# A change to a kernel

A Trainium2 kernel in raw Bass. Each change is traced through the code before it is run; then its result is given, and at the end why.

## The inputs

From the reference program:

~~~python
kernel_name = 'mk_flamingo_gated_d1_seqx_r2_4cf26c'
~~~

The reference program's inputs, by name, type and shape:

~~~text
x: float32 [8, 512, 512]
ctx_1024: float32 [8, 512, 512]
mask_BxS2_bf0: bool [8, 512]
g_xattn: float32 [1]
g_ffn: float32 [1]
L0_xattn_Wq: float32 [512, 512]
L0_xattn_bq: float32 [512]
L0_xattn_Wk: float32 [512, 512]
L0_xattn_bk: float32 [512]
L0_xattn_Wv: float32 [512, 512]
L0_xattn_bv: float32 [512]
L0_xattn_Wo: float32 [512, 512]
L0_xattn_bo: float32 [512]
L0_xattn_rel_bias: float32 [16, 127]
L0_ffn_w_ln1: float32 [512]
L0_ffn_Wq: float32 [512, 1024]
L0_ffn_Wkva: float32 [512, 96]
L0_ffn_Wkvb: float32 [64, 512]
L0_ffn_Wo: float32 [1024, 512]
L0_ffn_w_ln2: float32 [512]
L0_ffn_Wgate: float32 [512, 8]
L0_ffn_expert_bias: float32 [8]
L0_ffn_Wg: float32 [8, 512, 256]
L0_ffn_Wu: float32 [8, 512, 256]
L0_ffn_Wd: float32 [8, 256, 512]
L0_ffn_sWg: float32 [1, 512, 256]
L0_ffn_sWu: float32 [1, 512, 256]
L0_ffn_sWd: float32 [1, 256, 512]
~~~

## The kernel

This version passes the check below. Parts that the changes do not touch are left out, as marked.

~~~python
import itertools
from contextlib import ExitStack
import numpy as np
import concourse.bass as bass
from concourse import mybir
F32 = mybir.dt.float32
F16 = mybir.dt.float16
BF16 = mybir.dt.bfloat16
U8 = mybir.dt.uint8
I32 = mybir.dt.int32
ALU = mybir.AluOpType
ACT = mybir.ActivationFunctionType
AX_X = mybir.AxisListType.X
P = 128
B = 8
S = 512
D = 512
NT = S // P
NK = D // P
H = 16
DH = 32
# ... lines 22 to 24 left out
R = 64
E = 8
I = 256
NI = I // P
EPS = 1e-5
WS = 256.0
# ... lines 31 to 45 left out
def pass_a(nc, x, ctxt, maskb, g_gate, wq, bq, wk, bk, wv, bv, wo, bo, strips, bands, far, side_rows, ident, x1, mask_rows,
           qk_rows, sems):
    with ExitStack() as ctx:
        def sb(name, shape, dt=F32):
            return ctx.enter_context(nc.sbuf_tensor("a_" + name, shape, dt))
        used = []
        def sem(name):
            used.append(sems.enter_context(nc.semaphore("a_" + name)))
            return used[-1]
# ... lines 55 to 63 left out
        xn = sb("xn", [P, 2, D])
# ... lines 65 to 77 left out
        ones_f = sb("ones_f", [P, DH])
        b_hi, b_lo = bias[0:1], bias[DH:DH + 1]
        idn = sb("idn", [P, P])
# ... lines 81 to 104 left out
        w_loaded = [sem(f"w_loaded{i}") for i in range(2)]
        w_free, w_split = sem("w_free"), sem("w_split")
        b_loaded, b_zeroed, b_split = sem("b_loaded"), sem("b_zeroed"), sem("b_split")
        const_loaded, ones_set, power_set, idn_loaded = sem("const_loaded"), sem("ones_set"), sem("power_set"), sem("idn_loaded")
# ... lines 109 to 113 left out
        x_loaded = [sem(f"x_loaded{i}") for i in range(2)]
# ... lines 115 to 122 left out
        job_done, hi_done, left_dve, left_act = sem("job_done"), sem("hi_done"), sem("left_dve"), sem("left_act")
# ... lines 124 to 133 left out
        CT, XT, Q, K, V, SP, O, M = "ct", "xt", "q", "k", "v", "spread", "o", "m"
        G3 = NG - 1
        def run(first, n=4):
# ... lines 137 to 151 left out
        def pieces(kind, j):
# ... lines 153 to 166 left out
        def before(kind, b, count=lambda j: True):
# ... lines 168 to 173 left out
        def upto(kind, b, job, count=lambda j: True):
            r = done_order[kind]
            return before(kind, b, count) + sum(count(j) for j in r[:r.index(job) + 1])
# ... lines 177 to 200 left out
        SPLITS, LOW_SPLITS = (3, 16, 22, 34), (4, 18, 24, 36)
# ... lines 202 to 207 left out
        def sync(sp):
# ... lines 209 to 216 left out
            def stack(of, g, part):
# ... lines 218 to 223 left out
                if part:
                    rows = mask_rows.rearrange("(b h) n -> b h n", h=H)
# ... lines 226 to 385 left out
        def scalar(act):
            def split(n):
                act.wait_ge(w_loaded[n % 2], 16 * (n // 2 + 1))
                nc.scalar.activation(w_hi[n][:].rearrange("p k n -> p (k n)"), stage[:, n % 2, :], ACT.Copy,
                                     scale=WS).then_inc(w_free, 1)
# ... lines 391 to 469 left out
        def vector(dve):
            def split(n):
                dve.wait_ge(w_free, n + 1)
                nc.vector.scalar_tensor_tensor(out=w_lo[n][:].rearrange("p k n -> p (k n)"), in0=stage[:, n % 2, :],
                                               scalar=WS, in1=w_hi[n][:].rearrange("p k n -> p (k n)"),
                                               op0=ALU.mult, op1=ALU.subtract).then_inc(w_split, 1)
            def evict(kind, b, job):
# ... lines 477 to 499 left out
                if m in (CT, XT):
                    hi, lo = (ct_hi, ct_lo) if m == CT else (xt_hi, xt_lo)
                    c = slice(n * P, (n + 1) * P)
                    hi, lo, src, scale = hi[:, :, c], lo[:, :, c], src.rearrange("p (k q) -> p k q", q=P), 1.0
                else:
                    slot = 2 * (n % 2) + (m == K)
                    hi, lo, scale = qk_hi[:, slot, :], qk_lo[:, slot, :], (q_scale if m == Q else 1.0 / WS)
# ... lines 507 to 563 left out
        def tensor(pe):
# ... lines 565 to 623 left out
            def fill(kind, b, step, spreads):
# ... lines 625 to 690 left out
def pass_b(nc, x1, w_norm, wq, wkva, wkvb, wo, cos_sin, causal, later, side_rows, ident, z1, zero_row, qk_rows, first_pass, sems):
    with ExitStack() as ctx:
        def sb(name, shape, dt=F32):
            return ctx.enter_context(nc.sbuf_tensor("b_" + name, shape, dt))
        def sem(name):
            return sems.enter_context(nc.semaphore("b_" + name))
# ... lines 697 to 706 left out
        wb_hi = sb("wb_hi", [P, D], F16)
        wb_lo = sb("wb_lo", [P, D], F16)
        idn = sb("idn", [P, P])
        rot = sb("rot", [P, 4, S])
        tri = sb("tri", [P, STRIP])
        later_keys = sb("later_keys", [P, P])
        far = sb("far", [P, P], BF16)
        hidden = sb("hidden", [P, P], BF16)
        wn = sb("wn", [P, 2, NK])
        ones_f = sb("ones_f", [P, DH])
# ... lines 717 to 720 left out
        zero = sb("zero", [1, P])
        xn = sb("xn", [P, NT, D])
# ... lines 723 to 725 left out
        rc = sb("rc", [P, S])
        rs = sb("rs", [P, S])
        lat_hi = sb("lat_hi", [P, S], F16)
        lat_lo = sb("lat_lo", [P, S], F16)
# ... lines 730 to 747 left out
        rden = sb("rden", [P, S // DH])
        m_row = sb("m_row", [NT * HG, 2, P], F16)
        low = sb("low", [P, 2, NT * HG])
        stage = [ht_hi[:].rearrange("p k n -> p (k n)").bitcast(F32), ht_lo[:].rearrange("p k n -> p (k n)").bitcast(F32)
                 ] + [sums[:].rearrange("p t n -> p (t n)")] * 3
        w_loaded = [sem(f"w_loaded{i}") for i in range(2)]
        w_free, w_split, const_loaded, const_set, padded = (sem("w_free"), sem("w_split"), sem("const_loaded"), sem("const_set"),
                                                            sem("padded"))
        norm_loaded, norm_scaled, sides_stored, far_set = (sem("norm_loaded"), sem("norm_scaled"), sem("sides_stored"),
                                                           sem("far_set"))
        x_loaded, stats_done, mv_done, small_done, h_ready = (sem("x_loaded"), sem("stats_done"), sem("mv_done"),
                                                              sem("small_done"), sem("h_ready"))
        sums_loaded, z_ready = sem("sums_loaded"), sem("z_ready")
        job_done, hi_done, left_dve, left_act = sem("job_done"), sem("hi_done"), sem("left_dve"), sem("left_act")
# ... lines 762 to 767 left out
        zero_set, zeroed = sem("zero_set"), sem("zeroed")
# ... lines 769 to 783 left out
        HT, LAT, K, V, QN, QR, SP, O, M = "ht", "lat", "k", "v", "qn", "qr", "spread", "o", "m"
        G3 = NG - 1
        def run(first, n=4):
# ... lines 787 to 796 left out
        pieces = {j: at for j, at, _ in plan}
# ... lines 798 to 805 left out
        names = [j for j, _, _ in plan]
        ahead = [j for j in names if j[0] in (HT, LAT, V) or j[0] in (K, QN, QR) and j[1] < G3]
        behind = [j for j in names if j[0] == O or j == (SP, G3)]
        present = {"first": ahead, "zero": [j for j in names if j not in behind], "steady": names,
                   "last": [j for j in names if j not in ahead], "end": behind}
        done_order = {kind: sorted(js, key=lambda j: (pieces[j][-1], names.index(j))) for kind, js in present.items()}
        split_kinds = (HT, LAT, K, QN, QR)
        on_act = (V, M)
# ... lines 814 to 820 stand in the diff
            if kind == "steady":
                return size["first"] + size["zero"] + size["steady"] * (b - 1)
            return size["first"] + size["zero"] + size["steady"] * ROUNDS + (size["last"] if kind == "end" else 0)
        def before(kind, b, count=lambda j: True):
            return sized(kind, b, {k: sum(count(j) for j in r) for k, r in done_order.items()})
        def upto(kind, b, job, count=lambda j: True):
            r = done_order[kind]
            return before(kind, b, count) + sum(count(j) for j in r[:r.index(job) + 1])
        h_taken = {k: sum(done_order[k].index((HT, NT - 1)) < done_order[k].index(j) for j in done_order[k])
                   for k in ("first", "zero", "steady")}
# ... lines 831 to 867 left out
        loads = [(wa_hi[:], wa_lo[:], wkva.rearrange("(k p) n -> p k n", p=P), P, NK, R + DH),
                 (wb_hi[0:R, :], wb_lo[0:R, :], wkvb, R, 1, D),
# ... lines 870 to 876 stand in the diff
            return a.rearrange("p (k n) -> p k n", k=k) if len(src.shape) == 3 else a
# ... lines 878 to 889 stand in the diff
                    sp.dma_start(qk_rows[bass.ds(of * NG + g, 1), kind, half].rearrange("a p n -> p (a n)"), src[half][:]).then_inc(kept, 16)
            def rows(stack, row, of, g, kind, half):
                sp.dma_start(stack[row * DH:(row + 1) * DH, g * HG:(g + 1) * HG, :],
                             qk_rows[bass.ds(of * NG + g, 1), kind, half].rearrange("a (h p) n -> p (a h) n", p=DH)).then_inc(stacked[g], 16)
            def stack(kind, b, g):
                of = batch_of(b, g)
                first, second = ((QN, qn_hi, qn_lo, 1, qn_kept), (K, kn_hi, kn_lo, 0, kn_kept))[::1 if g in (1, G3) else -1]
                for m, hi, lo, slot, kept in (first, second):
                    sp.wait_ge(left_dve, upto(kind, b, (m, g), by_dve))
                    sp.nop(nofuse=True)
# ... lines 900 to 903 left out
                for to, row, src in ((k_stack[0], 1, kr_hi), (k_stack[1], 0, kr_hi), (k_stack[1], 2, kr_lo)):
                    sp.dma_start(to[row * DH:(row + 1) * DH, g * HG:(g + 1) * HG, :],
                                 src[KR, :].unsqueeze(1).broadcast_to([DH, HG, S])).then_inc(stacked[g], 16)
# ... lines 907 to 912 left out
                for to, row, half in ((q_stack[0], 0, 0), (q_stack[0], 2, 1), (q_stack[1], 1, 0)):
                    rows(to, row, of, g, 1, half)
            def rotated_rows(of, g, turned):
                sp.wait_ge(rot_lo, turned)
                sp.nop(nofuse=True)
                keep((qr_hi, qr_lo), of, g, 2, qr_kept)
                sp.wait_ge(qr_kept, of * (32 * NG) + 32 * (g + 1))
                sp.nop(nofuse=True)
                for to, row, half in ((q_stack[0], 1, 0), (q_stack[1], 0, 1), (q_stack[1], 2, 0)):
                    rows(to, row, of, g, 2, half)
            def weights(n):
                src = loads[n][2]
                if n >= 3:
                    sp.wait_ge(w_split, splits_before[n])
                sp.dma_start(staged(n), src).then_inc(w_loaded[n % 2], 16)
# ... lines 928 to 934 stand in the diff
                    sp.dma_start(xn[:], x1[bass.ds((b + 1) * 1, 1), :, :].rearrange("a (t p) n -> p (a t) n", p=P)).then_inc(x_loaded, 16)
                if kind == "first":
                    sp.dma_start(wn[:, 0, :], w_norm).then_inc(norm_loaded, 16)
# ... lines 938 to 940 left out
                    for dst, src in ((idn[:], ident), (rot[:], cos_sin), (tri[:], causal), (later_keys[:], later)):
                        sp.dma_start(dst, src).then_inc(const_loaded, 16)
# ... lines 943 to 946 left out
                    yield
                    rotated_rows(b + 1, 0, turns_upto(kind, b, 0))
# ... lines 949 to 954 stand in the diff
                if kind in ("zero", "steady", "last"):
                    rotated_rows(b, G3 - 1, before_turns(kind, b))
                    stack(kind, b, G3)
                    rotated_rows(b, G3, turns_upto(kind, b, G3))
                if kind == "last":
                    yield
                if kind in ("steady", "last", "end"):
                    for t in range(NT):
                        sp.wait_ge(left_dve, upto(kind, b, (O, t), by_dve))
                        sp.nop(nofuse=True)
                        sp.dma_start(z1[bass.ds((b - 1) * 1, 1), t * P:(t + 1) * P, :].rearrange("a p n -> p (a n)"),
                                     sums[:, t, :]).then_inc(z1_stored, 16)
                for g in range(G3 if kind in ("zero", "steady") else 0):
                    stack(kind, b, g)
                    if g < G3 - 1:
                        rotated_rows(batch_of(b, g), g, turns_upto(kind, b, g))
                    if g == 0:
# ... lines 972 to 977 stand in the diff
                sp.dma_start(sums[:], x1[bass.ds(b * 1, 1), :, :].rearrange("a (t p) n -> p (a t) n", p=P)).then_inc(sums_loaded, 16)
            sp.sem_inc(z1_stored, 16)
            yield from over(body)
            sp.wait_ge(z1_stored, 64 * B + 16)
            sp.nop(nofuse=True)
            sp.wait_ge(zeroed, 16)
        def gpsimd(pool):
# ... lines 985 to 1014 left out
            def rotate(kind, b, r, low_part):
                hi, lo = (kr_hi, kr_lo) if r == "k" else (qr_hi, qr_lo)
                if not low_part:
                    pool.wait_ge(rot_sin, turns_upto(kind, b, r))
                    nc.gpsimd.tensor_tensor(rc[:], rc[:], rs[:], ALU.add).then_inc(rot_sum, 1)
                    return
                pool.wait_ge(rot_hi, turns_upto(kind, b, r))
                nc.gpsimd.tensor_tensor(lo[:], rc[:], hi[:], ALU.subtract).then_inc(rot_lo, 1)
            def body(kind, b, u):
# ... lines 1024 to 1028 left out
                for step in range(STEPS):
# ... lines 1030 to 1039 left out
                        else:
                            pool.wait_ge(pooled, b * (NG * (GS - HG)) + adds(n - HG))
                        nc.gpsimd.tensor_tensor(sums_of, sums_of, probs(n), ALU.add).then_inc(pooled, 1)
# ... lines 1043 to 1051 stand in the diff
                    if (SP, g) in present[kind]:
                        groups = b * NG + (g if g < G3 else -1)
                        if off == 10:
# ... lines 1055 to 1062 left out
            nc.gpsimd.memset(zero[:], 0.0).then_inc(zero_set, 1)
            pool.wait_ge(const_set, 1)
            yield from over(body)
        def scalar(act):
# ... lines 1067 to 1070 left out
            def swap_pairs(kind, b, r, begin, end):
# ... lines 1072 to 1074 left out
                for i in range(2):
                    act.dma_start(rs[begin + i:end:2, :], qu[begin + 1 - i:end:2, :]).then_inc(swapped, 16)
            def evict(kind, b, u, job):
# ... lines 1078 to 1080 left out
                act.wait_ge(job_done, upto(kind, b, job))
                src, scale = bank_of(kind, job)[:], 1.0 / WS
                if m == V:
                    nc.scalar.activation(v[:, 1 - u, n, :], src, ACT.Copy, scale=scale).then_inc(left_act, 1)
                    return
                if m == M:
                    if kind != "zero" or n >= 2:
                        act.wait_ge(m_stacked[(n - 2) % NG], 16 * (b + (1 if n >= 2 else 0)))
                    nc.scalar.activation(m_row[:, n % 2, :], src[0:NT * HG, 0:P], ACT.Copy).then_inc(left_act, 1)
                    return
                if m == HT:
                    out, src, scale = ht_hi[:, :, n * P:(n + 1) * P], src.rearrange("p (k q) -> p k q", q=P), 1.0
                elif m == LAT:
                    swap_done(kind, b, "k")
                    nc.scalar.activation(qu[KR, :], src[KR], ACT.Copy, scale=scale).then_inc(kr_raw, 1)
# ... lines 1096 to 1099 left out
                elif m == QN:
                    reuse(act, kind, b, n, qn_kept)
                    out, scale = qn_hi[:], scale_nope
# ... lines 1103 to 1105 left out
                nc.scalar.activation(out, src, ACT.Copy, scale=scale).then_inc(hi_done, 1)
# ... lines 1107 to 1112 left out
            def rotated(kind, b, r):
                if r == "k":
                    if kind != "first":
                        act.wait_ge(stacked[G3], b * STK + STK)
# ... lines 1117 to 1121 left out
                nc.scalar.activation(out, src, ACT.Copy).then_inc(rot_hi, 1)
            def body(kind, b, u):
                if kind == "zero":
                    act.wait_ge(w_split, splits_before[-1])
                if kind == "steady" and b == 1:
                    act.sem_inc(past_first, 1)
                for step in range(STEPS):
# ... lines 1129 to 1133 left out
                    if has_unit(kind, n):
                        g, r = n // GS, n % GS
                        act.wait_ge(scored, b * UNITS + n + 1)
                        if r == 0 and not (kind == "zero" and g < 2):
                            act.wait_ge(job_done, upto(kind, b, (SP, (g - 2) % NG)) if g else before(kind, b))
# ... lines 1139 to 1152 left out
                    if kind in ("first", "zero", "steady") and READY <= step < READY + NT:
                        t = step - READY
                        act.wait_ge(small_done, (b + 1) * NS + NS)
                        nc.scalar.activation(xn[:, t, :], xn[:, t, :], ACT.Identity, scale=small[:, 1 - u, 7, t:t + 1],
                                             bias=small[:, 1 - u, 8, t:t + 1]).then_inc(h_ready, 1)
                    if kind in ("zero", "steady", "last") and RESIDUAL <= step < RESIDUAL + NT:
                        t = step - RESIDUAL
# ... lines 1160 to 1169 stand in the diff
                    if (SP, g) in present[kind]:
                        groups = b * NG + (g if g < G3 else -1)
                        if off == 9:
# ... lines 1173 to 1175 left out
                            nc.scalar.activation(o_un[:], out_bank[:], ACT.Copy).then_inc(vacated, 1)
                        if off == 12:
                            act.wait_ge(normed, groups + 1)
                            if g == 0 and kind in ("steady", "last"):
# ... lines 1180 to 1195 stand in the diff
                m, n = job
                if by_act(job):
                    return
                src, scale = bank_of(kind, job)[:], 1.0 / WS
                if is_split(job):
                    dve.wait_ge(hi_done, upto(kind, b, job, is_split))
                    if m in (LAT, QR):
# ... lines 1203 to 1206 left out
                        nc.vector.tensor_tensor(rc[part, :], src[part], rot[part, table, :], ALU.mult).then_inc(left_dve if m == QR else kr_cos, 1)
                        if m == QR:
                            return
                    if m == HT:
                        c = slice(n * P, (n + 1) * P)
                        hi, lo, src, scale = ht_hi[:, :, c], ht_lo[:, :, c], src.rearrange("p (k q) -> p k q", q=P), 1.0
                    elif m == LAT:
                        hi, lo, src = lat_hi[0:R + DH, :], lat_lo[0:R + DH, :], src[0:R + DH]
                    elif m == K:
                        hi, lo = kn_hi[:], kn_lo[:]
                    else:
                        hi, lo, scale = qn_hi[:], qn_lo[:], scale_nope
# ... lines 1219 to 1221 left out
                dve.wait_ge(job_done, upto(kind, b, job))
# ... lines 1223 to 1236 left out
            def times_sine(kind, b, r):
# ... lines 1238 to 1243 left out
                nc.vector.tensor_tensor(rs[part, :], rs[part, :], rot[part, table, :], ALU.mult).then_inc(rot_sin, 1)
            def moments(b, t):
                dve.wait_ge(x_loaded, (b + 1) * 16 + 16)
                if t == 0 and not (isinstance(b, int) and b < 0):
                    dve.wait_ge(small_done, (b + 1) * NS)
                nc.vector.bn_stats(stats[:, t, :], xn[:, t, :]).then_inc(stats_done, 1)
# ... lines 1250 to 1258 stand in the diff
            def body(kind, b, u):
                if kind == "steady" and b == 1:
                    dve.sem_inc(past_first, 1)
                for step in range(STEPS):
                    if kind == "first" and step == HANDED:
                        dve.wait_ge(first_pass.left_dve, first_pass.upto((O, NT - 1)))
                    if has_max(kind, step):
# ... lines 1266 to 1269 left out
                        dve.nop(nofuse=True)
                        nc.vector.tensor_tensor_reduce(out=max_bank[step % 2][:, 0:w], in0=max_bank[step % 2][:, 0:w],
                                                       in1=tri[:, at:at + w], scale=-1.0, scalar=3e38,
                                                       op0=ALU.add, op1=ALU.min,
# ... lines 1274 to 1295 stand in the diff
            def free(kind, b, job):
                mine = [j for j in names if j in present[kind] and place(kind, j) == place(kind, job)]
                prior = [j for j in mine if pieces[j][0] < pieces[job][0]]
                if prior:
                    last = max(prior, key=lambda j: pieces[j][-1])
                    assert pieces[last][-1] < pieces[job][0], (last, job)
# ... lines 1302 to 1312 left out
            def job_piece(kind, b, job, k):
# ... lines 1314 to 1320 left out
                elif m in (LAT, QN, QR):
                    if m == LAT and k == 0:
                        pe.wait_ge(left_dve, upto(kind, b, (HT, NT - 1), by_dve))
                    if kind == "first" and k == 0:
                        pe.wait_ge(w_split, splits_before[1 if m == LAT else 4])
# ... lines 1326 to 1329 left out
                elif m in (K, V):
                    if kind == "first":
                        pe.wait_ge(w_split, splits_before[2])
# ... lines 1333 to 1336 left out
                elif m == SP:
                    pe.wait_ge(pooled, b * (NG * (GS - HG)) + (n if n < G3 else -1) * (GS - HG) + (GS - HG))
# ... lines 1339 to 1347 left out
                if m not in long_kinds or k == NK - 1:
                    last.then_inc(job_done, 1)
            def fill(kind, b, step, spreads):
                for job in names:
                    if job not in present[kind] or (job[0] == SP) != spreads:
                        continue
                    for k, at in enumerate(pieces[job]):
                        if at == step:
                            if k == 0:
# ... lines 1357 to 1359 left out
                                if job[0] in (LAT, K, V):
                                    pe.nop(nofuse=True)
                            job_piece(kind, b, job, k)
            def body(kind, b, u):
                if kind == "zero":
                    pe.wait_ge(w_split, splits_before[-1])
                if kind == "steady" and b == 1:
                    pe.sem_inc(past_first, 1)
# ... lines 1368 to 1373 stand in the diff
                        g = n // GS % NG
                        h = g * HG + hh
# ... lines 1376 to 1403 left out
                    if has_unit(kind, n) and n % HG == HG - 1 and (beside or n % GS != GS - 1):
# ... lines 1405 to 1413 left out
                            last = mm(out_bank[hh * DH:(hh + 1) * DH, j * P:], v[:, slot, j, c:c + DH], probs(n - HG + 1 + hh),
                                      start=(j == 0), stop=(j == NT - 1), tile_position=(0, hh * DH))
# ... lines 1416 to 1424 stand in the diff
            eng.wait_ge(summed, (B - 1) * (UNITS // HG))
            eng.wait_ge(stacked[G3], B * STK)
# ... lines 1427 to 1429 left out
        done.idn, done.inputs_used, done.all_used = idn, inputs_used, all_used
# ... lines 1431 to 1435 left out
        self.left_dve, self.upto = left_dve, upto
def run_all(nc, one, two, three):
    joined, next_joined = B * UNITS + JOIN, B * UNITS + NEXT_JOIN
    def chained(second, third):
        for at, _ in enumerate(second):
# ... lines 1441 to 1446 left out
        for at, _ in enumerate(first):
            if at >= joined:
                next(later)
        for _ in later:
            pass
    with nc.Block() as block:
        @block.sync
        def _(sp):
# ... lines 1455 to 1462 left out
        def _(pool):
            merged(one.gpsimd(pool), two.gpsimd(pool), three.gpsimd(pool))
        @block.scalar
        def _(act):
            merged(one.scalar(act), two.scalar(act), three.scalar(act))
        @block.vector
        def _(dve):
            merged(one.vector(dve), two.vector(dve), three.vector(dve))
        @block.tensor
        def _(pe):
# ... lines 1473 to 1483 left out
def pass_c(nc, z_all, g_gate, w_norm, w_route, b_route, wg, wu, wd, swg, swu, swd, earlier, starts, landed, before_e, tokens,
           token_ids, slots, blank_rows, table, out, prior, sems):
    with ExitStack() as ctx:
        def sb(name, shape, dt=F32):
            return ctx.enter_context(nc.sbuf_tensor("c_" + name, shape, dt))
        def sem(name):
            return sems.enter_context(nc.semaphore("c_" + name))
# ... lines 1491 to 1502 left out
        xn = sb("xn", [P, NT, D])
        own_gu_hi = sb("own_gu_hi", [P, NK, 2 * I], F16)
        own_gu_lo = sb("own_gu_lo", [P, NK, 2 * I], F16)
        wn = sb("wn", [P, 2, NK])
# ... lines 1507 to 1528 left out
        idn = prior.idn
# ... lines 1530 to 1559 left out
        padded = sb("padded", [P, E])
# ... lines 1561 to 1576 left out
        const_loaded, const_set, r_loaded, gate_ready, wn_scaled = (sem("const_loaded"), sem("const_set"), sem("r_loaded"),
# ... lines 1578 to 1582 left out
        turned, xt_hi_done, xt_lo_done, up_done, tanhed, half_done, hidden, h_hi_done, h_lo_done, downed, out_done = (
            sem(n) for n in ("turned", "xt_hi_done", "xt_lo_done", "up_done", "tanhed", "half_done", "hidden", "h_hi_done",
# ... lines 1585 to 1622 left out
        def sync(sp):
# ... lines 1624 to 1631 left out
            def up_weights(e):
                if e:
                    sp.wait_ge(w_split, PARTS * (e - 1) + NK)
                for part, src in enumerate((swg[0], swu[0]) if e == 0 else (wg[e - 1], wu[e - 1])):
                    sp.dma_start(gu_stage[:, :, part * I:(part + 1) * I], src.rearrange("(k p) n -> p k n", p=P)).then_inc(gu_loaded, 16)
            def down_weights(e):
                if e:
                    sp.wait_ge(w_split, PARTS * e)
                sp.dma_start(d_stage[:], (swd[0] if e == 0 else wd[e - 1]).rearrange("(k p) n -> p k n", p=P)).then_inc(d_loaded, 16)
            prior.inputs_used(sp)
            for dst, src in ((wn[:, 0, :], w_norm), (br[:], b_route.rearrange("(a n) -> a n", a=1).broadcast_to([P, E])),
                             (gate[:, 0:1], g_gate.rearrange("(a n) -> a n", a=1).broadcast_to([P, 1])), (before_p[:], earlier),
                             (tok[:], tokens), (tok_ids[:], token_ids), (slot[:], slots), (start_row[:], starts), (land_at[:], landed), (before_x[:], before_e)):
                sp.dma_start(dst, src).then_inc(const_loaded, 16)
            load_z(0)
            sp.dma_start(r_stage[:], w_route.rearrange("(k p) n -> p k n", p=P)).then_inc(r_loaded, 16)
            up_weights(0)
            down_weights(0)
# ... lines 1650 to 1663 stand in the diff
                    sp.dma_start(table[0:E * CAP, :].rearrange("(e r) f -> r e f", e=E)[0:P], blank[:]).then_inc(blanked, 16)
                if b and b + 3 < B:
                    load_z(b + 3)
# ... lines 1667 to 1669 left out
            def enter(j, u, use):
                sp.wait_ge(entered[u], use * 16 + 16)
                sp.nop(nofuse=True)
# ... lines 1673 to 1683 left out
        def gpsimd(pool):
# ... lines 1685 to 1696 left out
            def write_records(b):
# ... lines 1698 to 1700 left out
                nc.gpsimd.tensor_copy(record[:, s, :, :, 0:2], tok[:, b * NT:(b + 1) * NT].unsqueeze(2).unsqueeze(3)
                                      .broadcast_to([P, NT, 2, 2])).then_inc(recorded, 1)
# ... lines 1703 to 1716 left out
            def scatter_some(b, n):
                known = B if b >= B - 2 else b + 1
                for _ in range(min(n, left[0] - (B - known) * NT)):
                    scatter(*next(tiles))
                    left[0] -= 1
# ... lines 1722 to 1743 left out
            for b in range(B):
                if b:
                    add_to_output(b - 1)
                if b + 1 == B:
                    scatter_some(b, B * NT)
# ... lines 1749 to 1765 stand in the diff
                if not at.within(0, 3):
                    pool.wait_ge(x_turned, j + (AHEAD - 3))
                pool.nop(nofuse=True)
# ... lines 1769 to 1799 left out
        def scalar(act):
# ... lines 1801 to 1807 left out
            def square(b, tiles=range(NT)):
# ... lines 1809 to 1811 left out
                for t in tiles:
                    nc.scalar.activation(xn[:, t, :], z[b % 4][:, t, :], ACT.Square, accum_out=squares[:, b % 3, t:t + 1]).then_inc(squared, 1)
            def normalise(b, tiles=range(NT)):
                act.wait_ge(rstd_done, 2 * b + 2)
                for t in tiles:
                    nc.scalar.activation(xn[:, t, :], z[b % 4][:, t, :], ACT.Copy, scale=rstd[:, b % 3, t:t + 1]).then_inc(xn_ready, 1)
            def scale_gate(b, tiles):
                act.wait_ge(xn_ready, NT * b + NT)
                for t in tiles:
                    nc.scalar.activation(z[b % 4][:, t, :], z[b % 4][:, t, :], ACT.Copy, scale=gate[:, 1:2]).then_inc(gated, 1)
            def up_weights(e, slices=range(NK)):
                act.wait_ge(gu_loaded, 32 * (e + 1))
                for k in slices:
                    nc.scalar.activation(up_halves(e, k)[0], gu_stage[:, k, :], ACT.Copy, scale=wn[:, 1, k:k + 1]).then_inc(w_hi_done, 1)
            def down_weights(e):
                act.wait_ge(d_loaded, 16 * (e + 1))
                nc.scalar.activation(down_halves(e)[0], d_stage[:], ACT.Copy, scale=WS).then_inc(w_hi_done, 1)
# ... lines 1829 to 1831 left out
            def squash(b, i):
# ... lines 1833 to 1835 left out
                nc.scalar.activation(th[:, i, :], chunk_bank[2 * i][:], ACT.Tanh, scale=0.5 / WS).then_inc(tanhed, 1)
            def hidden_high(b, i):
                act.wait_ge(hidden, NI * b + i + 1)
                if b:
                    act.wait_ge(downed, NT * b)
                nc.scalar.activation(h_hi[:, i, :], hid[:, i, :], ACT.Copy).then_inc(h_hi_done, 1)
            for s in range(OPENING):
# ... lines 1843 to 1848 left out
                if s == 4:
                    act.wait_ge(const_loaded, 16 * 10)
                    nc.scalar.activation(gate[:, 1:2], gate[:, 0:1], ACT.Tanh).then_inc(gate_ready, 1)
                if s == 5:
                    act.wait_ge(gate_ready, 1)
                    nc.scalar.activation(gate[:, 2:3], gate[:, 1:2], ACT.Copy, scale=1.0 / (WS * HS)).then_inc(gate_ready, 1)
                if s in (6, 7):
                    act.wait_ge(wn_scaled, 1)
                    act.wait_ge(r_loaded, 16)
                    for k in range(2 * (s - 6), 2 * (s - 5)):
                        nc.scalar.activation(r_hi[:, k, :], r_stage[:, k, :], ACT.Copy, scale=wn[:, 1, k:k + 1]).then_inc(w_hi_done, 1)
# ... lines 1860 to 1936 left out
        def vector(dve):
# ... lines 1938 to 1943 left out
            def up_weights(e, slices=range(NK)):
                for k in slices:
                    dve.wait_ge(w_hi_done, NK + PARTS * e + k + 1)
                    hi, lo = up_halves(e, k)
                    v.scalar_tensor_tensor(out=lo, in0=gu_stage[:, k, :], scalar=wn[:, 1, k:k + 1], in1=hi, op0=ALU.mult,
                                           op1=ALU.subtract).then_inc(w_split, 1)
            def down_weights(e):
                dve.wait_ge(w_hi_done, NK + PARTS * (e + 1))
                hi, lo = down_halves(e)
                v.scalar_tensor_tensor(out=lo, in0=d_stage[:], scalar=WS, in1=hi, op0=ALU.mult, op1=ALU.subtract).then_inc(w_split, 1)
# ... lines 1954 to 1996 left out
            def find_spare():
                rank(v.scalar_tensor_tensor(out=left_out[:, 1], in0=chosen[:, 0, 0:2, :], scalar=float(CAP), in1=left_out[:, 0],
                                            op0=ALU.mult, op1=ALU.add))
                after_rank()
                for i in range(2):
                    for e in range(E):
                        v.tensor_scalar(filler[:, i, e, :], slot[:], left_out[:, 1, i, e:e + 1], None, ALU.is_equal).then_inc(spare_found, 1)
# ... lines 2004 to 2078 left out
            def activate(b, i):
# ... lines 2080 to 2086 left out
                v.scalar_tensor_tensor(out=hid[:, i, :], in0=hid[:, i, :], scalar=DOWN, in1=chunk_bank[2 * i + 1][:], op0=ALU.mult,
                                       op1=ALU.mult).then_inc(hidden, 1)
# ... lines 2089 to 2096 left out
            for s in range(OPENING):
# ... lines 2098 to 2102 left out
                if s == 1:
                    dve.wait_ge(const_loaded, 16 * 10)
                    v.tensor_scalar(wn[:, 1, :], wn[:, 0, :], WS, None, ALU.mult).then_inc(wn_scaled, 1)
# ... lines 2106 to 2128 left out
                read_ranks(b)
                place_rows(b)
            for b in range(B):
# ... lines 2132 to 2139 stand in the diff
                    lay_starts()
                    lay_blocks()
                activate(b, 0)
                if more:
                    low(b + 1, 2)
# ... lines 2145 to 2150 stand in the diff
                activate(b, 1)
                if early:
                    settle(b + 1)
# ... lines 2154 to 2361 left out
def kernel(**inputs):
# ... lines 2363 to 2378 left out
    far = rel.shape[1] // 2
# ... lines 2380 to 2421 left out
    mask_rows = nc.dram_tensor("mask_rows", (B * H, S), F16, kind="Internal").ap()
# ... lines 2423 to 2438 left out
~~~

## The check

Each version is built for the chip and then run in the instruction-level simulator with its race detector on. The run must end, and the outputs must be finite and agree with the reference within bounds. A version can fail by a data race, a semaphore race, a deadlock, NaN or inf, wrong values, a read of memory that it has not written, or a refusal by the build. The simulator fills memory that was never written with NaN and refuses most reads of bytes that still belong to an earlier tile.

## Change 1, to the kernel above

~~~diff
--- before.py
+++ after.py
@@ -814,7 +814,9 @@
         long_kinds = (LAT, QN, QR, O)
         turns = {"first": ["k"] + list(range(G3)), "zero": [G3, "k"] + list(range(G3)), "steady": [G3, "k"] + list(range(G3)),
                  "last": [G3], "end": []}
-        turn_step = {G3: 16, "k": 29, 0: 39, 1: 52, 2: 61}
+        turn_steps = {G3: 16, "k": 29, 0: 39, 1: 52, 2: 61}
+        def turn_step(kind, r):
+            return 36 if (kind, r) == ("first", 0) else turn_steps[r]
         def sized(kind, b, size):
             if kind in ("first", "zero"):
                 return 0 if kind == "first" else size["first"]
@@ -870,7 +872,10 @@
                  (wq_hi[:, :, 0:D], wq_lo[:, :, 0:D], wq[:, 0:D].rearrange("(k p) n -> p k n", p=P), P, NK, D),
                  (wq_hi[:, :, D:2 * D], wq_lo[:, :, D:2 * D], wq[:, D:2 * D].rearrange("(k p) n -> p k n", p=P), P, NK, D),
                  (wo_hi[:], wo_lo[:], wo.rearrange("(g p) n -> p g n", p=P), P, NG, D)]
-        SPLITS = {0: 0, 1: 1, 2: 2, 3: 9, 4: 50}
+        SPLITS = {0: (0, range(NK)), 1: (1, range(1)), 50: (4, range(0, 1)), 52: (4, range(1, 2)), 54: (4, range(2, 3)), 56: (4, range(3, 4))}
+        SPLITS.update({at: (2, range(k, k + 1)) for k, at in enumerate((2, 4, 6, 8))})
+        SPLITS.update({at: (3, range(k, k + 1)) for k, at in enumerate((14, 16, 17, 20))})
+        SETUP, CONSTANTS = 7, 20
         def staged(n):
             _, _, src, rows, k, w = loads[n]
             a = stage[n][0:rows, 0:k * w]
@@ -878,12 +883,12 @@
         def split_parts(n):
             hi, lo, _, _, nk, _ = loads[n]
             src = staged(n)
-            if n in (0, 2, 3):
-                return [(hi[:, k, :], lo[:, k, :], src[:, k, :], wn[:, 1, k:k + 1]) for k in range(nk)]
+            if n != 1:
+                return [(hi[:, k, :], lo[:, k, :], src[:, k, :], WS if n == 4 else wn[:, 1, k:k + 1]) for k in range(nk)]
             return [(hi, lo, src, WS)]
         splits_before = [0]
         for n in range(len(loads)):
-            splits_before.append(splits_before[-1] + (NK if n in (0, 2, 3) else 1))
+            splits_before.append(splits_before[-1] + (1 if n == 1 else NK))
         def sync(sp):
             def keep(src, of, g, kind, kept):
                 for half in range(2):
@@ -928,7 +933,7 @@
             def body(kind, b, u):
                 if kind == "steady" and b == 1:
                     sp.sem_inc(past_first, 1)
-                if kind in ("first", "zero", "steady"):
+                if kind in ("first", "steady"):
                     if kind != "first":
                         sp.wait_ge(job_done, before(kind, b) - after_ht[kind])
                         sp.nop(nofuse=True)
@@ -949,6 +954,9 @@
                     yield
                     sp.dma_start(k_stack[1][LOW:LOW + 1, :, :], side_rows[1:2].unsqueeze(1).broadcast_to([1, H, S])).then_inc(sides_stored, 16)
                     stack(kind, b, 1)
+                    sp.wait_ge(job_done, upto(kind, b, (HT, NT - 1)))
+                    sp.nop(nofuse=True)
+                    sp.dma_start(xn[:], x1[1:2, :, :].rearrange("a (t p) n -> p (a t) n", p=P)).then_inc(x_loaded, 16)
                     rotated_rows(b + 1, 1, turns_upto(kind, b, 1))
                     stack(kind, b, 2)
                     return
@@ -972,6 +980,7 @@
                         residual(b)
                 if kind == "last":
                     residual(b)
+                    yield
             def residual(b):
                 sp.wait_ge(z1_stored, b * 64 + 16)
                 sp.nop(nofuse=True)
@@ -1043,9 +1052,9 @@
                     if kind in ("first", "zero", "steady") and step == SMALLS:
                         norms(b, u)
                     for r in turns[kind]:
-                        if turn_step[r] == step:
+                        if turn_step(kind, r) == step:
                             rotate(kind, b, r, False)
-                        if turn_step[r] + 2 == step:
+                        if turn_step(kind, r) + 2 == step:
                             rotate(kind, b, r, True)
                     g, off = divmod(step, GS)
                     g = (g - 1) % NG
@@ -1160,10 +1169,16 @@
                         act.wait_ge(sums_loaded, b * 16 + 16)
                         nc.scalar.activation(sums[:, t, :], sums[:, t, :], ACT.Identity, scale=small[:, u, 1, t:t + 1],
                                              bias=small[:, u, 2, t:t + 1]).then_inc(z_ready, 1)
-                    if kind == "first" and step in SPLITS.values():
-                        split([n for n in SPLITS if SPLITS[n] == step][0])
+                    if kind == "first" and step in SPLITS:
+                        split(*SPLITS[step])
+                    if kind == "first" and step == SETUP:
+                        act.wait_ge(const_loaded, 64)
+                        nc.scalar.activation(far[:], idn[:], ACT.Copy, scale=1e15).then_inc(far_set, 1)
+                        nc.scalar.activation(hidden[:], later_keys[:], ACT.Copy, scale=1e-15).then_inc(far_set, 1)
+                        act.wait_ge(zero_set, 1)
+                        act.dma_start(zero_row.rearrange("a (c n) -> a c n", n=P), zero[:].unsqueeze(1).broadcast_to([1, NK, P])).then_inc(zeroed, 16)
                     for r in turns[kind]:
-                        if turn_step[r] + 1 == step:
+                        if turn_step(kind, r) + 1 == step:
                             rotated(kind, b, r)
                     g, off = divmod(step, GS)
                     g = (g - 1) % NG
@@ -1180,16 +1195,12 @@
                                 act.wait_ge(job_done, upto(kind, b, (O, NT - 1)))
                             nc.scalar.activation(o_hi[:, g, :], o_un[:], ACT.Copy).then_inc(o_hi_done, 1)
                     yield
-            def split(n):
+            def split(n, parts):
                 act.wait_ge(w_loaded[n % 2], 16 * (n // 2 + 1))
-                for hi, _, src, scale in split_parts(n):
+                if n in (0, 2, 3):
+                    act.wait_ge(norm_scaled, 1)
+                for hi, _, src, scale in [split_parts(n)[i] for i in parts]:
                     nc.scalar.activation(hi, src, ACT.Copy, scale=scale).then_inc(w_free, 1)
-            act.wait_ge(zero_set, 1)
-            act.dma_start(zero_row.rearrange("a (c n) -> a c n", n=P), zero[:].unsqueeze(1).broadcast_to([1, NK, P])).then_inc(zeroed, 16)
-            act.wait_ge(norm_scaled, 1)
-            act.wait_ge(const_loaded, 64)
-            nc.scalar.activation(far[:], idn[:], ACT.Copy, scale=1e15).then_inc(far_set, 1)
-            nc.scalar.activation(hidden[:], later_keys[:], ACT.Copy, scale=1e-15).then_inc(far_set, 1)
             yield from over(body)
         def vector(dve):
             def evict(kind, b, job):
@@ -1250,9 +1261,10 @@
                 dve.wait_ge(stats_done, (b + 1) * NT + t + 1)
                 dve.nop(nofuse=True)
                 nc.vector.bn_aggr(mv[:, t, :], stats[:, t, :]).then_inc(mv_done, 1)
-            def split(n):
+            def split(n, parts):
                 done = splits_before[n]
-                for i, (hi, lo, src, scale) in enumerate(split_parts(n)):
+                for i in parts:
+                    hi, lo, src, scale = split_parts(n)[i]
                     dve.wait_ge(w_free, done + i + 1)
                     nc.vector.scalar_tensor_tensor(out=lo, in0=src, scalar=scale, in1=hi, op0=ALU.mult,
                                                    op1=ALU.subtract).then_inc(w_split, 1)
@@ -1274,22 +1286,23 @@
                                                        accum_out=low[:, g % 2, hh * NT + i:hh * NT + i + 1]).then_inc(lowered, 1)
                     if kind in ("first", "zero", "steady") and MOMENTS <= step < MOMENTS + NT:
                         moments(b, step - MOMENTS)
-                    if kind == "first" and step in SPLITS.values():
-                        split([n for n in SPLITS if SPLITS[n] == step][0])
+                    if kind == "first" and step in SPLITS:
+                        split(*SPLITS[step])
+                    if kind == "first" and SETUP <= step < SETUP + len(fills):
+                        nc.vector.memset(*fills[step - SETUP]).then_inc(padded, 1)
+                    if kind == "first" and step == CONSTANTS:
+                        dve.wait_ge(const_loaded, 64)
                     for job in ended(kind, step - 1):
                         evict(kind, b, job)
                     for r in turns[kind]:
-                        if turn_step[r] - 1 == step:
+                        if turn_step(kind, r) - 1 == step:
                             times_sine(kind, b, r)
                     yield
-            for a, fill in ((ones_f, 1.0), (rc, 0.0), (rs, 0.0)):
-                nc.vector.memset(a[:], fill).then_inc(padded, 1)
-            for rows in (wb_hi[R:P, :], wb_lo[R:P, :], lat_hi[R + DH:P, :], lat_lo[R + DH:P, :]):
-                nc.vector.memset(rows, 0.0).then_inc(padded, 1)
+            fills = ((ones_f[:], 1.0), (rc[:], 0.0), (rs[:], 0.0), (wb_hi[R:P, :], 0.0), (wb_lo[R:P, :], 0.0),
+                     (lat_hi[R + DH:P, :], 0.0), (lat_lo[R + DH:P, :], 0.0))
             dve.wait_ge(norm_loaded, 16)
             nc.vector.tensor_scalar(wn[:, 1, :], wn[:, 0, :], WS, None, ALU.mult).then_inc(norm_scaled, 1)
             dve.wait_ge(norm_scaled, 1)
-            dve.wait_ge(const_loaded, 64)
             yield from over(body)
         def tensor(pe):
             mm = nc.tensor.matmul
@@ -1368,6 +1381,11 @@
                 for step in range(STEPS):
                     if kind == "first" and step == HANDED:
                         pe.wait_ge(first_pass.left_dve, first_pass.upto((O, NT - 1)))
+                    if kind == "first" and step == pieces[HT, 0][0]:
+                        pe.wait_ge(const_loaded, 64)
+                    if kind == "first" and step == CONSTANTS:
+                        pe.wait_ge(far_set, 2)
+                        pe.wait_ge(padded, 7)
                     n = step - L
                     if has_unit(kind, n):
                         j, hh = divmod(n % GS, HG)
@@ -1416,9 +1434,6 @@
                         last.then_inc(summed, 1)
                     fill(kind, b, step, True)
                     yield
-            pe.wait_ge(const_loaded, 64)
-            pe.wait_ge(far_set, 2)
-            pe.wait_ge(padded, 7)
             yield from over(body)
         def inputs_used(eng):
             eng.wait_ge(first_cleared, 1)
@@ -1650,14 +1665,18 @@
             load_z(1)
             sp.dma_start(table, blank_rows).then_inc(blanked, 16)
             yield
+            up_weights(1)
+            down_weights(1)
+            yield
             prior.all_used(sp)
             load_z(2)
             sp.wait_ge(prior.z1_stored, 64 * B + 16)
             sp.nop(nofuse=True)
             load_z(3)
             for b in range(B):
-                up_weights(b + 1)
-                down_weights(b + 1)
+                if b:
+                    up_weights(b + 1)
+                    down_weights(b + 1)
                 if b == 1:
                     sp.wait_ge(blank_set, 3)
                     sp.wait_ge(blanked, 16)
@@ -1749,17 +1768,15 @@
                     continue
                 write_records(b)
                 if b > 1:
-                    scatter_some(b, 2)
+                    scatter_some(b, 1)
                 low_part(b, 0)
-                if b > 1:
-                    scatter_some(b, 1)
                 if b + 2 < B:
                     rms(b + 2)
                 low_part(b, 1)
                 if b + 2 == B:
                     write_records(b + 1)
                 if b:
-                    scatter_some(b, 2 if b > 1 else NT)
+                    scatter_some(b, NT)
             def gather(at):
                 j, u = at.n, at.slot
                 pool.wait_ge(from_set, j + 1)
@@ -2132,8 +2149,6 @@
                 more, early = b + 1 < B, b + 2 == B
                 if more:
                     settle(b)
-                    if b == 0:
-                        find_spare()
                     low(b + 1, 0)
                     low(b + 1, 1)
                 else:
@@ -2145,6 +2160,8 @@
                     low(b + 1, 3)
                 else:
                     low_part(0)
+                if b == 0:
+                    find_spare()
                 up_weights(b + 1)
                 if early:
                     choose(b + 1)
~~~

### Trace

1. Hunks in order.
 - `turn_step` becomes a function; only ("first", 0) moves, 39 to 36 (`rc`, `rs`, `qr_*`, `rot_*` semaphores).
 - `SPLITS` is now keyed by step with slices. `SETUP = 7`, `CONSTANTS = 20`. Load 4 splits in NK parts, altering `splits_before`, `w_free`, `w_split`.
 - Sync of pass b: "zero" no longer loads `xn`; "first" loads `x1[1:2]` instead. "last" gains a `yield`.
 - Scalar: `far`, `hidden` and the `zero_row` DMA move to step 7; the `norm_scaled` wait moves into `split`.
 - Vector: seven memsets move to steps 7 to 13; the `const_loaded` wait moves to step 20.
 - Tensor: the `const_loaded` wait moves to the first HT piece; `far_set` and `padded` move to step 20.
 - Pass c: weights for expert 1 load before `prior.all_used`; scatter counts are regrouped; `find_spare` moves later in batch 0.

2. Split counts. NK = 4. `splits_before` becomes [0, 4, 5, 9, 13, 17]; it ended in 14. Scalar walks steps 0, 1, 2/4/6/8, 14/16/17/20, 50/52/54/56, so `w_free` rises 4, 5, 6..9, 10..13, 14..17. Vector waits `done + i + 1`: load 2 slice 0 waits 6, load 3 slice 3 waits 13, load 4 slice 3 waits 17. Each value names exactly the producer's slice. Readers use `splits_before[4]` (13) for QN/QR, `splits_before[2]` (5) for K/V, and `splits_before[-1]` (17) at "zero". The counts agree.

3. Is load 4's operand legal in slices? `loads[4]` has k = NG, and `range(3, 4)` with `G3 = NG - 1` used as group 3 fits NG = 4. `staged(4)` is three-dimensional, so `src[:, k, :]` is [P, D], matching `wo_hi[:, k, :]`. The scale is the float WS. SBUF to SBUF throughout, all starting at partition 0.

4. Staging reuse. Loads 2, 3 and 4 share `sums`. `weights(n)` waits `w_split >= splits_before[n]`: 9 before load 3 and 13 before load 4. `w_split` 9 comes from vector step 8 and follows `w_free` 9, so both readers are finished. Later, `residual(0)` overwrites `sums`. The visible route to it in "zero" is through `stack(kind, b, g)`, which waits on vector evictions queued behind step 56. The Trainium skill gives VectorE a strict FIFO queue, and each vector split has itself waited for scalar's read. Ordered.

5. Could the later value 13 stall sync? It now comes at vector step 20 rather than 9. The positions of `weights(3)` and `weights(4)` among lines 943 to 946 are left out. Vector steps up to 20 need `x_loaded` and `const_loaded`; the constants are issued in the printed loop ahead of those lines. No printed line makes a cycle.

6. Removed prologue waits on scalar: `zero_set`, `norm_scaled`, `const_loaded`. `split` waits `norm_scaled` for loads 0, 2 and 3, which use `wn[:, 1, ...]`; loads 1 and 4 use WS. `far` and `hidden` read `idn` and `later_keys` after `act.wait_ge(const_loaded, 64)`, all four constant DMAs. The `zero_row` DMA follows `zero_set`, which pool sets before its own `const_set` wait. At the end sync still waits `zeroed` 16.

7. Removed waits on tensor. HT needs `idn`: `step == pieces[HT, 0][0]` waits 64 before that step's `fill`. Padding rows of `wb_*` and `lat_*` matter for K and V. The seven memsets run at steps 7 to 13, and tensor waits `padded` 7 at step 20. Could K or V start earlier? They need `lat_hi`, from LAT. The k turn, which works on LAT's rotary rows, starts at step 28, and K and V follow LAT. The plan is left out, but step 20 sits well before 28 and this looks safe.

8. `rs` is memset by vector at step 9 and written by scalar's `swap_pairs` DMA. Scalar's LAT eviction waits `job_done`, which tensor signals after its `padded` wait provided LAT ends past step 20. That carries the order; `fills` itself is bound before `over(body)` starts.

9. Vector reads `rot` at LAT and QR evictions and in `times_sine`, first at step 28 for the latter. `dve.wait_ge(const_loaded, 64)` at step 20 stands ahead of evictions in the step. `tri` is read only by `has_max` steps.

10. `turn_step("first", 0) = 36`: vector 35, pool 36, scalar 37, pool 38. The k turn occupies 28 to 31, so the shared `rc`, `rs` do not interleave. If (QR, 0) ended after step 34, sine would precede the cosine product. The plan is left out; the known bound is the old sine step, 38. This stays a residual risk with no printed contradiction.

11. Moved `xn` load. Old: at "zero", wait `before("zero", 0) - after_ht["zero"]`. New: `upto("first", b, (HT, NT - 1))`. Last users of `xn` are HT transposes; these follow scalar's in-place normalise and vector's `bn_stats`. `job_done` rises in tensor order, since matmuls complete in program order per the Trainium skill, so the count covers all four HT jobs. `x_loaded` goes 16, 32; `moments` at b = 0 waits 32; the "steady" b = 1 load makes 48. Removing "zero" keeps one load per batch. Sync was already behind `stack(kind, b, 1)`, whose evictions come after HT, so the new wait cannot hang.

12. Is `x1[1]` in DRAM by then? Pass b joins at `B * UNITS + JOIN`, and the printed `x1[0]` load has no wait beside it. Pass a's store waits are left out. Batch 1 of 8 is old by the join; nothing printed leaves it unordered.

13. Extra yields on sync. "last" now gives way after `residual(b)`, and pass c gives way after `up_weights(1)` and `down_weights(1)`. They wait `w_split` 4 and 5, produced by vector from expert 0. Could that block sync while vector needs sync? "end" needs `sums_loaded`, issued before the yield; z1 stores in "end" feed sync and later `load_z`. The merging lines 1455 to 1462 are left out. On printed lines the wait is satisfiable, because expert 0's loads are issued before the first yield.

14. `gu_stage` and `d_stage` reuse: `w_split` 4 and 5 mean vector has read, and it waited `w_hi_done`. `if b:` prevents a second load of expert 1; `gu_loaded` keeps 32 per expert.

15. Scatter counts: for b from 2 to 6, 2+1+2 becomes 1+4, five per batch either way. At b = 6 the first call takes tile 24, batch 6, already recorded; the next four take 25 to 28, after `write_records(7)`. No tile precedes its records.

16. `find_spare` moves behind `activate(0, 0)` and `low(1, 3)`. It reads `chosen[:, 0, 0:2, :]` and `left_out`. Consumers of `spare_found` are left out, so a cycle through `activate` cannot be shown.

17. Weighing: no certain fault is visible. The riskiest new access is the early `xn` load, closed by `sp.wait_ge(job_done, upto(kind, b, (HT, NT - 1)))`. Remaining doubt lies in the hidden plan for step 35 and in `find_spare`'s consumers. The forecast is a pass.

Verdict before the run: it passes the check (chance of passing: 70 in 100).

### Result

The version failed with a semaphore race.

~~~text
SemaphoreRace: Activation (I-8557) waits for semaphore $166 b_w_loaded0 >= 16, which can be met by SP (I-792) (incremented it to 16) and also by SP (I-794) (incremented it to 32): on hardware the wait may pass after either.
~~~

## Trying a fix

Activation's I-8557 is the wait of `split(0, ...)`: `w_loaded[0]` for 16 * (0 // 2 + 1) = 16. SP's I-792 is likely `weights(0)` and I-794 `weights(2)`, which shares that semaphore and brings it to 32. `weights(n)` waits only for `n >= 3`, so both loads can be in flight, and engine increments of load 2 can fill load 0's count. Before the change, scalar first waited `const_loaded` 64; those DMAs likely stand behind both loads in the queue, so both counts had arrived. Moving that wait to step 7 exposed the pair. A repair can order load 2's increments after load 0's. Waiting on SP does so without another semaphore or delaying scalar's setup. Loads 3 and 4 already wait `w_split` 9 and 13, behind the earlier splits.

~~~diff
--- before.py
+++ after.py
@@ -928,4 +928,6 @@
             def weights(n):
                 src = loads[n][2]
+                if n == 2:
+                    sp.wait_ge(w_loaded[0], 16)
                 if n >= 3:
                     sp.wait_ge(w_split, splits_before[n])
~~~

SP issues load 2 only after load 0's full 16, so the increment to 32 follows every increment that scalar's wait counts. Load 0 needs no later SP instruction, provided it is issued first as the message suggests, so no cycle arises. No count or space changes. The remaining risk is another order that the removed `const_loaded` waits supplied, or a fault in the early `xn` load or the new yields that this message hid. Chance of passing: 66 in 100.

The patched version passed the check.

The pass bears out the shared `w_loaded[0]` as the fault; the patched version was not run on a chip. The wait on SP cures it by ordering load 2's increments behind load 0's. It gives up the overlap of these two loads and holds back whatever SP issues after them. That load 0 is issued first, and the constants after both loads, was a guess at left-out lines. Loads 1 and 3 need no like wait.

## Why change 1 failed

The deciding rule is that an increment which a wait did not count but which can fill its count, and which the waiting engine does not already know to have arrived, is safe only when it is ordered after that wait, or after the increments that the wait counted. Load 2's was ordered after neither. The Trainium skill's DMA page agrees: when two DMAs in flight share one semaphore, a wait for the first one's count can pass before that DMA has landed. The likely protection before was scalar's prologue wait on `const_loaded`.

A chip could be harmed (not run): early engine completions of load 2 can fill load 0's count, so scalar could read `ht_hi` staging before load 0 has landed.

The trace in hindsight. Step 6 went wrong. It lists "Removed prologue waits on scalar: `zero_set`, `norm_scaled`, `const_loaded`" and asks only whether the data each wait names is still covered. What else `const_loaded` may have ordered, namely the `w_loaded` increments of DMAs issued ahead of the constants, was never asked.

Step 2 recounts `w_free` and `w_split` correctly, but no step counts `w_loaded`. The printed code was enough to raise the fault: `.then_inc(w_loaded[n % 2], 16)`, the guard `if n >= 3`, and `act.wait_ge(w_loaded[n % 2], 16 * (n // 2 + 1))`. With n = 0 and n = 2 these give one semaphore and two increments with no wait inside `weights` between them; the calls of `weights` are left out. Step 17's forecast of a pass was therefore false. It named the `xn` load as riskiest, which the patched version keeps and passes with.

To carry over. When a change removes or delays a startup wait, recount every semaphore that later waits on that engine use. An increment that such a wait does not count but that can fill its count must, unless the engine already knows that it has arrived, be ordered after the wait, or after the increments that the wait counts.
